# Overlapping consecutive scatter batches: split scatter semaphores, and tile-0 sums carried into the next batch's last tile

A Trainium2 kernel in raw Bass, reviewed for correctness before it was run.

## The reference

~~~python
import numpy as np
import jax
import jax.numpy as jnp
def _softmax(x, axis=-1):
    return jax.nn.softmax(x, axis=axis)
def _gelu(x):
    return jax.nn.gelu(x, approximate=True)
def _silu(x):
    return jax.nn.silu(x)
def _sigmoid(x):
    return jax.nn.sigmoid(x)
def _layernorm(x, axis=-1, eps=1e-05):
    m = jnp.mean(x, axis=axis, keepdims=True)
    v = jnp.var(x, axis=axis, keepdims=True)
    return (x - m) / jnp.sqrt(v + eps)
def _scatter_add(tgt, idx, src, axis=0):
    return tgt.at[idx].add(src)
def _segment_sum(src, seg, n):
    return jax.ops.segment_sum(src, seg, n)
kernel_name = 'mk_gnn_preln_d1_gnn_r64_02fad3'
def setup_inputs(seed: int=0):
    np.random.seed(seed)
    _w = jnp.asarray
    def _rec_inputs():
        import jax
        import jax.numpy as jnp
        _gk = jax.random.key(seed)
        x = -0.000929 + 1 * jax.random.normal(jax.random.fold_in(_gk, 1), (100000, 32), jnp.float32)
        src = jax.random.randint(jax.random.fold_in(_gk, 2), (25000,), 0, 100000, jnp.int32)
        dst = jax.random.randint(jax.random.fold_in(_gk, 3), (25000,), 0, 100000, jnp.int32)
        _o = jnp.argsort(dst, stable=True)
        src = src[_o]
        dst = dst[_o]
        edge_attr_4 = 0.00086875 + 0.999764 * jax.random.normal(jax.random.fold_in(_gk, 11), (25000, 4), jnp.float32)
        edge_attr_8 = jax.random.uniform(jax.random.fold_in(_gk, 12), (25000, 8), jnp.float32, 0.0, 1)
        return (x, src, dst, edge_attr_4, edge_attr_8)
    x, src, dst, edge_attr_4, edge_attr_8 = _rec_inputs()
    def _L0_gnn_setup():
        import jax, jax.numpy as jnp
        import numpy as np
        N = 512
        E = 8192
        MUL = 8
        NB = 8
        HR = 64
        NTP = 4 * MUL * MUL
        AVG_NEI = 16.0
        INV_SQRT3 = 1.0 / np.sqrt(3.0)
        ALPHA = 1.0 / np.sqrt(2.0 * MUL)
        key = jax.random.key(seed)
        ks = jax.random.split(key, 12)
        h = jax.random.normal(ks[0], (N, 4 * MUL), jnp.float32)
        edge_index = jax.random.randint(ks[1], (2, E), 0, N)
        edge_sh = jax.random.normal(ks[2], (E, 4), jnp.float32)
        edge_radial = jax.random.uniform(ks[3], (E, NB), jnp.float32)
        def lin(k, fi, fo):
            return (jax.random.normal(k, (fi, fo), jnp.float32) / np.sqrt(fi)).astype(jnp.float32)
        W1 = lin(ks[4], NB, HR)
        b1 = jnp.zeros((HR,), jnp.float32)
        W2 = lin(ks[5], HR, HR)
        b2 = jnp.zeros((HR,), jnp.float32)
        W3 = lin(ks[6], HR, NTP)
        b3 = jnp.zeros((NTP,), jnp.float32)
        Ws = jax.random.normal(ks[7], (MUL, MUL), jnp.float32)
        Wv = jax.random.normal(ks[8], (MUL, MUL), jnp.float32)
        return dict(h=h, edge_index=edge_index, edge_sh=edge_sh, edge_radial=edge_radial, n_atoms=N, W1=W1, b1=b1, W2=W2, b2=b2, W3=W3, b3=b3, Ws=Ws, Wv=Wv)
    _L0_gnn_all = _L0_gnn_setup()
    _L0_gnn_in = {k: v for k, v in _L0_gnn_all.items() if k in ('W1', 'b1', 'W2', 'b2', 'W3', 'b3', 'Ws', 'Wv')}
    del _L0_gnn_all
    return {'x': x, 'src': src, 'dst': dst, 'edge_attr_4': edge_attr_4, 'edge_attr_8': edge_attr_8, 'L0_gnn_W1': _L0_gnn_in['W1'], 'L0_gnn_b1': _L0_gnn_in['b1'], 'L0_gnn_W2': _L0_gnn_in['W2'], 'L0_gnn_b2': _L0_gnn_in['b2'], 'L0_gnn_W3': _L0_gnn_in['W3'], 'L0_gnn_b3': _L0_gnn_in['b3'], 'L0_gnn_Ws': _L0_gnn_in['Ws'], 'L0_gnn_Wv': _L0_gnn_in['Wv']}
def reference(x, src, dst, edge_attr_4, edge_attr_8, L0_gnn_W1, L0_gnn_b1, L0_gnn_W2, L0_gnn_b2, L0_gnn_W3, L0_gnn_b3, L0_gnn_Ws, L0_gnn_Wv):
    import jax
    import jax.numpy as jnp
    def _L0_gnn_ref(h, edge_index, edge_sh, edge_radial, n_atoms, W1, b1, W2, b2, W3, b3, Ws, Wv):
        import jax, jax.numpy as jnp
        import numpy as np
        N = 512
        E = 8192
        MUL = 8
        NB = 8
        HR = 64
        NTP = 4 * MUL * MUL
        AVG_NEI = 16.0
        INV_SQRT3 = 1.0 / np.sqrt(3.0)
        ALPHA = 1.0 / np.sqrt(2.0 * MUL)
        src, dst = (edge_index[0], edge_index[1])
        x = jax.nn.silu(edge_radial @ W1 + b1)
        x = jax.nn.silu(x @ W2 + b2)
        tpw = x @ W3 + b3
        P = MUL * MUL
        W00 = tpw[:, 0 * P:1 * P].reshape(-1, MUL, MUL)
        W110 = tpw[:, 1 * P:2 * P].reshape(-1, MUL, MUL)
        W01 = tpw[:, 2 * P:3 * P].reshape(-1, MUL, MUL)
        W10 = tpw[:, 3 * P:4 * P].reshape(-1, MUL, MUL)
        hs = h[:, :MUL]
        hv = h[:, MUL:].reshape(-1, MUL, 3)
        hs_e = hs[src]
        hv_e = hv[src]
        sh0 = edge_sh[:, 0]
        sh1 = edge_sh[:, 1:4]
        m0 = ALPHA * (jnp.einsum('eu,euw->ew', hs_e * sh0[:, None], W00) + INV_SQRT3 * jnp.einsum('eui,ei,euw->ew', hv_e, sh1, W110))
        m1 = ALPHA * (jnp.einsum('eu,ei,euw->ewi', hs_e, sh1, W01) + jnp.einsum('eui,euw->ewi', hv_e * sh0[:, None, None], W10))
        messages = jnp.concatenate([m0, m1.reshape(-1, 3 * MUL)], axis=-1)
        agg = jax.ops.segment_sum(messages, dst, num_segments=n_atoms) / np.sqrt(AVG_NEI)
        self0 = hs @ Ws / np.sqrt(MUL)
        self1 = jnp.einsum('nui,uw->nwi', hv, Wv) / np.sqrt(MUL)
        h_self = jnp.concatenate([self0, self1.reshape(-1, 3 * MUL)], axis=-1)
        return h_self + agg
    edge_index = jnp.stack([src, dst])
    h = jnp.maximum(_layernorm(x, axis=-1), 0.0)
    x = x + _L0_gnn_ref(h, edge_index, edge_attr_4, edge_attr_8, 100000, L0_gnn_W1, L0_gnn_b1, L0_gnn_W2, L0_gnn_b2, L0_gnn_W3, L0_gnn_b3, L0_gnn_Ws, L0_gnn_Wv)
    return x
_drawn_inputs = setup_inputs
def setup_inputs(seed=0):
    import zlib
    import numpy as np
    out = dict(_drawn_inputs(seed))
    spreads = {'L0_gnn_b1': (0.0, 0.8), 'L0_gnn_b2': (0.0, 2.0), 'L0_gnn_b3': (0.0, 2.0)}
    factors = {'edge_attr_4': 3.787,
     'edge_attr_8': 8.0,
     'L0_gnn_W1': 4.731,
     'L0_gnn_W2': 4.337,
     'L0_gnn_W3': 3.972,
     'L0_gnn_Ws': 8.0,
     'L0_gnn_Wv': 6.018}
    for name, (base, spread) in spreads.items():
        noise = np.random.default_rng([zlib.crc32(name.encode()), seed]).standard_normal(out[name].shape)
        drawn = base * np.exp(spread * noise) if base else spread * noise
        out[name] = jnp.asarray(drawn.astype(out[name].dtype))
    for name, factor in factors.items():
        out[name] = (out[name] * factor).astype(out[name].dtype)
    return out
~~~

## The kernel before

This version passed the check below.

Parts that the change does not touch are left out, as marked.

~~~python
import numpy as np
import concourse.bass as bass
from concourse import mybir
from contextlib import ExitStack
def gnn_layer(nc, x, src, dst, edge_sh, edge_radial, W1, b1, W2, b2, W3, b3, Ws, Wv, out):
    f32, bf16, i32 = mybir.dt.float32, mybir.dt.bfloat16, mybir.dt.int32
    ALU = mybir.AluOpType
    ACT = mybir.ActivationFunctionType
    X = mybir.AxisListType.X
    ds = bass.ds
    P = 128
    N, D = x.shape
    E = src.shape[0]
    MUL = Ws.shape[0]
    NB, HR = W1.shape
    NTP = W3.shape[1]
    EPS = 1e-5
    SCALE = float(1.0 / np.sqrt(2.0 * MUL) / np.sqrt(16.0))
    INV_SQRT3 = float(1.0 / np.sqrt(3.0))
    SELF = float(1.0 / np.sqrt(MUL))
    R = 16
    FULL = N // (P * R)
    CH = [(c * P * R, P, R) for c in range(FULL)]
# ... lines 24 to 28 left out
    NCH = len(CH)
    XS = 8
    DBODY = 8
    DLOOP = FULL // DBODY
    T = E // P
    TAIL = E - T * P
    UT, BT = 8, 4
    NU = T // UT
    NQ = 2 * NU + 1
    assert T + 1 == NU * UT + BT and TAIL > 0
    EARLY = NU // 2
    assert EARLY * 4 == FULL
    GT, GM, GL = 10, 17, 5
    GF = EARLY * GT + GM
    assert GF + GL * (NU // 2 - 1) + BT == T + 1
    DR = D + 1
    BW = BT * P
    HL = (NU // 2 - 2) // 2
    NS = 4
# ... lines 48 to 53 left out
    with ctx:
        def sb(name, shape, dt=f32):
            return ctx.enter_context(nc.sbuf_tensor(name, shape, dt))
        def sem(name):
            return ctx.enter_context(nc.semaphore(name))
# ... lines 59 to 105 left out
        x1 = sb("x1", [P, 4 * P])
        x2 = sb("x2", [P, 2, 4 * P])
        coef = sb("coef", [P, 2, UT, 6 * MUL])
        dotp = sb("dotp", [P, UT * 3 * MUL])
        prod = sb("prod", [P, BT, 6 * 64])
        red = sb("red", [P, BT, 4, MUL])
        outer = sb("outer", [P, BT, 3 * MUL])
        msg = sb("msg", [P, 2, BT, DR])
        dcol = sb("dcol", [P, NS, BT])
        dsq = sb("dsq", [P, BT * BW])
        eq = sb("eq", [P, 2, BT * BW])
        lcnt = sb("lcnt", [P, NS, BT])
        dmt_all = sb("dmt_all", [P, T + 1])
        first = sb("first", [P, BT])
        idx_f = sb("idx_f", [P, BT])
        idx_i = sb("idx_i", [P, NS, BT], i32)
        sums = sb("sums", [P, NS, BT * DR])
        ps = ctx.enter_context(nc.psum_tensor("ps", [P, 8 * 512], f32))
        def bank(b, n=1):
            return ps[:, b * 512:(b + n) * 512]
        psXT = [bank(0), bank(1)]
        psXC = [bank(2), bank(3)]
        psY = [bank(4), bank(5)]
        psV = [bank(6)[:, 0:R], bank(6)[:, R:2 * R]]
        psTP = [bank(0, 2), bank(2, 2)]
        psMLP = bank(7)
        psER = bank(6)[:, 0:P]
        psDT = bank(4)
        psSUM = bank(5)[:, 0:BT * DR]
        names = """selfw_zero zeroed w_loaded selfw_loaded selfw_scaled selfw_placed pool_const dve_const b3_split b3_placed
            spare_stored landed dst_pad dst_loaded dst_cast sh_loaded
            xsum_done xc_done xT_ready xT_copied xc_ready rs_done v_ready y_ready std_done rstd_done y_used o_done
            gsum_done gc_done gsq_done gvar_done gstd_done grstd_done h_done
            erT_ready erT_copied l1_ready x1_done l2_ready x2_done
            dot_done coef_done tp_ready prod_done red_done outer_done msg_done
            dcol_done dT_ready sq_done eq_done first_done idxf_done idx_done
            sum_ready sums_done scattered erlast_loaded dve_zero b3_scaled""".split()
        s = {n: sem(n) for n in names}
        x_loaded = [sem(f"x_loaded{i}") for i in range(XS)]
        stored = [sem(f"stored{i}") for i in range(XS)]
        src_loaded, src_pad, srclast_loaded = sem("src_loaded"), sem("src_pad"), sem("srclast_loaded")
        gathered = [sem(f"gathered{i}") for i in range(3)]
        er_loaded = [sem(f"er_loaded{i}") for i in range(2)]
        def rows(ap, c, base):
            _, p, r = CH[min(base, NCH - 1)]
            r0 = c * (P * R) if base < FULL else CH[base][0]
            return ap[ds(r0, p * r), :].rearrange("(p r) d -> p (r d)", p=p), p, r * D
        def unit_first(n):
            return GF + (n - EARLY - 1) * GL
        def unit_slot(odd):
            return 1 if odd else 2
        def unit_count(half, odd):
            return half * GL + (EARLY // 2 * GT + GL if odd else GL)
        block = ctx.enter_context(nc.Block())
        @block.sync
        def _(sp):
# ... lines 162 to 207 left out
            load_er(1, 1)
            sp.dma_start(er[2][:, 0:lt * NB], er_main[:, NU * UT * NB:T * NB]).then_inc(s["erlast_loaded"], 16)
            sp.dma_start(er[2][0:TAIL, lt * NB:(lt + 1) * NB], edge_radial[T * P:E, :]).then_inc(s["erlast_loaded"], 16)
            sp.dma_start(sh_all[0:TAIL, T * 4:T * 4 + 4], edge_sh[T * P:E, :]).then_inc(s["sh_loaded"], 16)
            sp.wait_ge(src_pad, 1)
# ... lines 213 to 243 left out
        def _(pool):
            pool.memset(ident[:, :], 0.0).then_inc(s["pool_const"], 1)
            pool.wait_ge(s["pool_const"], 1)
            pool.affine_select(out=ident[:, :], in_=ident[:, :], compare_op=ALU.not_equal, fill=1.0, base=0,
                               pattern=[[-1, P]], channel_multiplier=1).then_inc(s["pool_const"], 1)
            def gather(t, i, slot):
                pool.indirect_dma_start(xg[slot][:, i * D:(i + 1) * D], None, x,
                                        bass.IndirectOffsetOnAxis(ap=src_all[:, t:t + 1], axis=0))\
                    .then_inc(gathered[slot], 16)
            pool.wait_ge(src_loaded, 16)
            for n in range(EARLY):
                if n >= 2:
                    pool.wait_ge(s["gc_done"], n - 1)
                for i in range(GT):
                    gather(n * GT + i, i, n % 2)
                if n == 1:
                    pool.iota(rank_w[:, :], pattern=[[1, 1]], base=(127 + 63) << 23, channel_multiplier=-(1 << 23))\
                        .then_inc(s["pool_const"], 1)
                    pool.iota(trash_i[:, :], pattern=[[P, BT]], base=N, channel_multiplier=1).then_inc(s["pool_const"], 1)
                    pool.iota(dst_i[:, T:T + 1], pattern=[[1, 1]], base=N + (BT - 1) * P, channel_multiplier=1)\
                        .then_inc(s["dst_pad"], 1)
            pool.wait_ge(s["gc_done"], EARLY - 1)
            for i in range(GM):
                gather(EARLY * GT + i, i, 0)
            for i in range(GL):
                gather(GF + i, i, 2)
            pool.wait_ge(s["gc_done"], EARLY)
            for i in range(GL):
                gather(GF + GL + i, i, 1)
            def scatter(q, k):
                pool.wait_ge(s["idx_done"], q + 1)
                if k != 0:
                    pool.wait_ge(s["scattered"], q * 16 * BT)
                pool.nop(nofuse=True).then_inc(s["landed"], 1)
                for a in range(BT):
                    pool.indirect_dma_start(out, bass.IndirectOffsetOnAxis(ap=idx_i[:, k % NS, a:a + 1], axis=0),
                                            sums[:, k % NS, a * DR:a * DR + D], None, compute_op=ALU.add)\
                        .then_inc(s["scattered"], 16)
            def edge_pass(v):
                n, slot = EARLY + 3 + v, unit_slot(v % 2)
                t0 = unit_first(n)
                tiles = max(0, min(GL, T + 1 - t0))
                if tiles > 0:
                    if t0 + tiles > T:
                        pool.wait_ge(srclast_loaded, 16)
                    pool.wait_ge(s["gc_done"], n - 1)
                for k in range(4):
                    for i in range(k * tiles // 4, (k + 1) * tiles // 4):
                        gather(t0 + i, i, slot)
                    scatter(4 * v + k, 4 * v + k)
            for k in range(XS):
                pool.wait_ge(stored[k], 16 * len(range(k, NCH, XS)))
            pool.wait_ge(s["spare_stored"], 16)
            for v in range(NU // 2):
                edge_pass(v)
            scatter(NQ - 1, NQ - 1)
            pool.wait_ge(s["scattered"], NQ * 16 * BT)
        @block.scalar
        def _(act):
            def copy_xT(c, base):
                _, p, r = CH[base]
                n = r // 4 * P if base >= FULL else R * D
                act.wait_ge(s["xT_ready"], c + 1)
                if base >= 4:
                    act.wait_ge(s["xc_ready"], c - 3)
                act.activation(xTs[:, base // 2 % 2, 0:n], psXT[0][:, 0:n], ACT.Copy).then_inc(s["xT_copied"], 2)
            def relu_square(c, base):
                _, p, r = CH[base]
                n = r // 4 * P if base >= FULL else R * D
                if base % 2 == 0:
                    act.wait_ge(s["xc_ready"], c + 1)
                    centred = psXC[base // 2 % 2]
                else:
                    act.wait_ge(s["xT_ready"], c + 1)
                    centred = psXT[1]
                if base >= 2:
                    act.wait_ge(s["y_ready"], c - 1)
                if p < P:
                    n = p
                act.activation(sqT[:, base % 2, 0:n], centred[:, 0:n], ACT.Square)
                act.activation(rT[:, base % 2, 0:n], centred[:, 0:n], ACT.Relu).then_inc(s["rs_done"], 1)
            def node_std(c, base):
                _, p, r = CH[base]
# ... lines 327 to 329 left out
                act.activation(nstd[0:p, base % 2, 0:r], psV[base % 2][0:p, 0:r], ACT.Sqrt,
                               bias=epscol[0:p, :]).then_inc(s["std_done"], 1)
            def feat_square(n, w):
                act.wait_ge(s["gc_done"], n + 1)
                act.activation(gsq[:, 0:w * D], gc[:, 0:w * D], ACT.Square).then_inc(s["gsq_done"], 1)
            def feat_std(n, w):
                act.wait_ge(s["gvar_done"], n + 1)
                act.activation(gstd[:, 0:w], gvar[:, 0:w], ACT.Sqrt, bias=epscol[:, :], scale=1.0 / D)\
                   .then_inc(s["gstd_done"], 1)
            act.wait_ge(s["dve_const"], 1)
            act.activation(table_warm[:, :], epscol[:, :], ACT.Sqrt)
            def mlp_in(u, k):
                act.wait_ge(s["erT_ready"], u + 1)
                if k > 0:
                    act.wait_ge(s["l1_ready"], u)
                act.activation(erT[:, :], psER if k > 0 else psMLP[:, 0:P], ACT.Copy).then_inc(s["erT_copied"], 1)
            def mlp_one(u, k, w=4 * P):
                act.wait_ge(s["l1_ready"], u + 1)
                if k > 0:
                    act.wait_ge(s["l2_ready"], u)
                act.activation(x1[:, 0:w], psMLP[:, 0:w], ACT.Silu, bias=b1col[:, :]).then_inc(s["x1_done"], 1)
            def mlp_two(u, k, w=4 * P):
                act.wait_ge(s["l2_ready"], u + 1)
                if k > 1:
                    act.wait_ge(s["tp_ready"], 2 * u - 2)
                act.activation(x2[:, k % 2, 0:w], psMLP[:, 0:w], ACT.Silu, bias=b2col[:, :]).then_inc(s["x2_done"], 1)
            def dst_col(q, k):
                if k >= NS:
                    act.wait_ge(s["sq_done"], q - NS + 1)
                act.activation(dcol[:, k % NS, :], dst_f[:, ds(q * BT, BT)], ACT.Copy).then_inc(s["dcol_done"], 1)
            def node_step(c, base, i):
                if base < NCH and base % 2 == 0:
                    copy_xT(c, base)
                if 1 <= base <= NCH:
                    relu_square(c - 1, base - 1)
                if 2 <= base <= NCH + 1:
                    node_std(c - 2, base - 2)
                if 4 <= base < FULL:
                    n = 2 * i + base % 8 // 4 - 1
                    if base % 4 == 1:
                        feat_square(n, GT)
# ... lines 371 to 393 left out
            for c in range(FULL, NCH + 2):
                node_step(c, c, DLOOP)
            def copy_sums(q, k):
                act.wait_ge(s["sum_ready"], q + 1)
                if k >= NS:
                    act.wait_ge(s["landed"], q - NS + 2)
                act.activation(sums[:, k % NS, :], psSUM, ACT.Copy).then_inc(s["sums_done"], 1)
            def dst_square(q, k):
                act.wait_ge(s["dT_ready"], q + 1)
                act.wait_ge(s["dcol_done"], q + 1)
                if k >= 1:
                    act.wait_ge(s["eq_done"], q)
                for b in range(BT):
                    m = act.activation(dsq[:, b * BW:b * BW + (BT - b) * P], psDT[:, b * P:BW], ACT.Square,
                                       bias=dcol[:, k % NS, b:b + 1], scale=-1.0)
                m.then_inc(s["sq_done"], 1)
            def dst_equal(q, k):
                act.wait_ge(s["sq_done"], q + 1)
                if k >= 2:
                    act.wait_ge(s["sum_ready"], q - 1)
                if k >= NS:
                    act.wait_ge(s["idx_done"], q - NS + 1)
                e = eq[:, k % 2, :]
                act.activation(e.rearrange("p (b n) -> p b n", b=BT)[:, :, 0:P],
                               dsq[:, :].rearrange("p (b n) -> p b n", b=BT)[:, :, 0:P], ACT.Relu,
                               bias=onecol[:, :], scale=-4.0)
                for b in range(BT - 1):
                    o = slice(b * BW + P, b * BW + (BT - b) * P)
                    m = act.activation(e[:, o], dsq[:, o], ACT.Relu, bias=onecol[:, :], scale=-4.0,
                                       accum_out=lcnt[:, k % NS, b:b + 1])
                m.then_inc(s["eq_done"], 1)
            feat_std(EARLY, GM)
            act.wait_ge(s["w_loaded"], 16 * (2 + 8 + UT))
            mlp_one(0, 0)
            mlp_in(1, 1)
            mlp_two(0, 0)
            dst_square(0, 0)
            mlp_one(1, 1)
            dst_equal(0, 0)
            mlp_two(1, 1)
            def edge_pass(v, first, last):
                n = EARLY + 1 + v
                for h in range(2):
                    u, k = 2 * v + h, (h if first else h + 4)
                    q, kq = 2 * u, 2 * k
                    end = last and h == 1
                    if not end:
                        mlp_in(u + 2, k + 2)
                    if not (first and h == 0):
                        copy_sums(q - 1, kq - 1)
                    dst_square(q + 1, kq + 1)
                    if h == 0 and not first:
                        feat_std(n - 1, GL)
                    if not end:
                        mlp_one(u + 2, k + 2, 2 * P if last else 4 * P)
                        dst_col(q + 3, kq + 3)
                    dst_equal(q + 1, kq + 1)
                    if h == 1:
                        feat_square(n, BT if last else GL)
                    copy_sums(q, kq)
                    dst_square(q + 2, kq + 2)
                    if not end:
                        mlp_two(u + 2, k + 2, 2 * P if last else 4 * P)
                        dst_col(q + 4, kq + 4)
                    dst_equal(q + 2, kq + 2)
# ... lines 459 to 466 left out
        def _(pe):
# ... lines 468 to 511 left out
            def er_turn(u, k, slot, loads):
                if slot < 2:
                    pe.wait_ge(er_loaded[slot], 16 * loads)
                else:
                    pe.wait_ge(s["erlast_loaded"], 32)
                if k > 0:
                    pe.wait_ge(s["erT_copied"], u)
# ... lines 519 to 548 left out
            def dst_rows(q, k):
                pe.wait_ge(s["dcol_done"], q + 1)
                if k >= 1:
                    pe.wait_ge(s["sq_done"], q)
                else:
                    pe.wait_ge(s["y_used"], NCH - 1)
                for b in range(BT):
                    m = pe.transpose(psDT[:, b * P:(b + 1) * P], dcol[:, k % NS, b:b + 1].to_broadcast([P, P]), ident[:, :])
                m.then_inc(s["dT_ready"], 1)
            def node_step(c, base):
                if base < NCH:
                    transposes(c, base)
                if 1 <= base <= NCH and base % 2 == 1:
                    centre(c - 1, base - 1)
                if 2 <= base <= NCH + 1:
# ... lines 564 to 578 left out
                    node_step(i * DBODY + k, k + DBODY)
            for c in range(FULL, NCH + 2):
                node_step(c, c)
            def sum_batch(q, k):
                pe.wait_ge(s["msg_done"], q + 1)
                pe.wait_ge(s["eq_done"], q + 1)
                if k >= 1:
                    pe.wait_ge(s["sums_done"], q)
                for a in range(BT):
                    for b in [a] + list(range(a)):
                        o, n = b * BW + (a - b) * P, (DR if b == a else D)
                        m = pe.matmul(psSUM[:, a * DR:a * DR + n], eq[:, k % 2, o:o + P], msg[:, k % 2, b, 0:n],
                                      start=(b == a), stop=(b == a - 1 or a == 0))
                m.then_inc(s["sum_ready"], 1)
            er_turn(1, 1, 1, 1)
            layer2(0, 0)
            dst_rows(0, 0)
            pe.wait_ge(s["b3_placed"], 32)
            layer3(0, 0, 0)
            layer1(1, 1)
            layer2(1, 1)
            def edge_pass(v, first, last):
                for h in range(2):
                    u, k = 2 * v + h, (h if first else h + 4)
                    q, kq = 2 * u, 2 * k
                    end = last and h == 1
                    layer3(q + 1, kq + 1, u)
                    dst_rows(q + 1, kq + 1)
                    if not end:
                        er_turn(u + 2, k + 2, 2 if last else h, v + 2)
                    if not (first and h == 0):
                        sum_batch(q - 1, kq - 1)
                    if not end:
                        layer1(u + 2, k + 2, 2 if last else 4)
                    layer3(q + 2, kq + 2, u + 1)
                    dst_rows(q + 2, kq + 2)
                    sum_batch(q, kq)
                    if not end:
                        layer2(u + 2, k + 2, 2 if last else 4)
            edge_pass(0, True, False)
            with pe.Fori(1, NU // 2 - 1) as v:
                edge_pass(v, False, False)
            edge_pass(NU // 2 - 1, False, True)
            sum_batch(NQ - 2, NQ - 2)
            sum_batch(NQ - 1, NQ - 1)
        @block.vector
        def _(dve):
            dve.memset(onecol[:, :], 1.0)
            dve.memset(epscol[:, :], EPS).then_inc(s["dve_const"], 1)
            dve.memset(wself32[:, :], 0.0)
# ... lines 629 to 638 left out
            dve.memset(center[:, :], 0.0)
            dve.memset(ones3[:, :], 0.0).then_inc(s["dve_zero"], 1)
            dve.wait_ge(s["dve_zero"], 1)
            dve.memset(ones3[0:3, :], 1.0)
            for g in range(4):
                dve.memset(ones_g[g * D:(g + 1) * D, g:g + 1], 1.0 / D)
                m = dve.memset(center[g * D:(g + 1) * D, g * D:(g + 1) * D], -1.0 / D)
            m.then_inc(s["dve_zero"], 1)
            dve.wait_ge(s["dve_zero"], 2)
            dve.wait_ge(s["pool_const"], 2)
            dve.tensor_tensor(center[:, :], center[:, :], ident[:, :], ALU.add).then_inc(s["dve_const"], 1)
            def scale_weights():
                dve.wait_ge(s["w_loaded"], 16 * (2 + 8 + UT))
                for w in (w3blk, b3f):
# ... lines 653 to 655 left out
                    m = dve.tensor_scalar(v[:, :, MUL * MUL:2 * MUL * MUL], v[:, :, MUL * MUL:2 * MUL * MUL],
                                          SCALE * INV_SQRT3, None, ALU.mult)
                    m.then_inc(s["b3_scaled"], 1)
                dve.wait_ge(s["b3_scaled"], 2)
                dve.tensor_copy(b3rows[0:1, :], b3f[:, :]).then_inc(s["b3_scaled"], 1)
                dve.wait_ge(s["b3_scaled"], 3)
                dve.tensor_tensor(b3f[:, :], b3f[:, :], b3rows[0:1, :], ALU.subtract).then_inc(s["b3_scaled"], 1)
                dve.wait_ge(s["b3_scaled"], 4)
                dve.tensor_copy(b3mid[:, :], b3f[:, :]).then_inc(s["b3_scaled"], 1)
                dve.wait_ge(s["b3_scaled"], 5)
                dve.tensor_tensor(b3r[:, :], b3f[:, :], b3mid[:, :], ALU.subtract).then_inc(s["b3_scaled"], 1)
                dve.wait_ge(s["b3_scaled"], 6)
                dve.tensor_copy(b3lo[:, :], b3r[:, :]).then_inc(s["b3_split"], 1)
            def row_sums(c, base):
                _, p, r = CH[base]
                dve.wait_ge(x_loaded[base % XS], loaded_count(c, base))
                dve.tensor_reduce(nsum[0:p, base // 2 % 2, 0:r], xin[0:p, base % XS, 0:r * D].rearrange("p (r d) -> p r d", d=D),
                                  X, ALU.add).then_inc(s["xsum_done"], 2)
            def centre_rows(c, base):
                _, p, r = CH[base]
# ... lines 676 to 679 left out
                dve.scalar_tensor_tensor(out=xc[0:p, k, 0:r * D].rearrange("p (r d) -> p r d", d=D),
                                         in0=nsum[0:p, k, 0:r].rearrange("p (r a) -> p r a", a=1).to_broadcast([p, r, D]),
                                         scalar=-1.0 / D, in1=xin[0:p, base % XS, 0:r * D].rearrange("p (r d) -> p r d", d=D),
                                         op0=ALU.mult, op1=ALU.add).then_inc(s["xc_done"], 2)
            def loaded_count(c, base):
                if isinstance(c, int):
# ... lines 686 to 691 left out
            def node_scale(c, base):
# ... lines 693 to 698 left out
                dve.tensor_tensor(o, psY[base % 2][0:p, 0:r * D].rearrange("p (r d) -> p r d", d=D),
                                  nrstd[0:p, base % 2, 0:r].rearrange("p (r a) -> p r a", a=1).to_broadcast([p, r, D]),
                                  ALU.mult).then_inc(s["y_used"], 1)
            def node_add(c, base):
                _, p, r = CH[base]
                dve.wait_ge(s["y_used"], c + 1)
                dve.tensor_tensor(oc[0:p, base % XS, 0:r * D], oc[0:p, base % XS, 0:r * D], xin[0:p, base % XS, 0:r * D],
                                  ALU.add).then_inc(s["o_done"], 1)
            loop = {}
            def store_count(c, base):
# ... lines 709 to 713 left out
            def feat_sum(n, slot, count, w):
                dve.wait_ge(gathered[slot], count)
                dve.tensor_reduce(gsum[:, 0:w], gathered_rows(slot, w), X, ALU.add).then_inc(s["gsum_done"], 1)
            def feat_centre(n, slot, w):
                dve.wait_ge(s["gsum_done"], n + 1)
# ... lines 719 to 731 left out
            def feat_scale(n, t0, w):
                dve.wait_ge(s["grstd_done"], n + 1)
                dve.scalar_tensor_tensor(out=h_all[:, ds(t0 * D, w * D)].rearrange("p (t d) -> p t d", d=D),
                                         in0=gc[:, 0:w * D].rearrange("p (t d) -> p t d", d=D), scalar=0.0,
                                         in1=grstd[:, 0:w].rearrange("p (t a) -> p t a", a=1).to_broadcast([P, w, D]),
                                         op0=ALU.max, op1=ALU.mult).then_inc(s["h_done"], 1)
            def node_step(c, base, i):
                n = 2 * i + base % 8 // 4 - 1
# ... lines 740 to 774 left out
            dve.wait_ge(s["selfw_loaded"], 64)
            dve.tensor_scalar(wself32[:, :], wself32[:, :], SELF, None, ALU.mult).then_inc(s["selfw_scaled"], 1)
            for k in range(DBODY):
                node_step(k, k, 0)
# ... lines 779 to 790 left out
            dve.tensor_tensor(dmt_all[:, :].rearrange("p (q t) -> p q t", t=BT),
                              dst_f[:, :].rearrange("p (q t) -> p q t", t=BT),
                              trash[:, :].rearrange("p (a t) -> p a t", a=1).to_broadcast([P, NQ, BT]), ALU.subtract)
            with dve.Fori(1, DLOOP) as i:
                loop["i"] = i
# ... lines 796 to 799 left out
            def coefs(u, k, w=UT):
# ... lines 801 to 806 left out
                dve.tensor_tensor(dp, hv.rearrange("p t (u i) -> p t u i", i=3),
                                  sh[:, :, 1:4].rearrange("p t (a i) -> p t a i", a=1).to_broadcast([P, w, MUL, 3]),
                                  ALU.mult)
                m = dve.tensor_tensor(c[:, :, 0:MUL], hs, sh[:, :, 0:1].to_broadcast([P, w, MUL]), ALU.mult)
                m.then_inc(s["dot_done"], 1)
                dve.tensor_tensor(c[:, :, 3 * MUL:6 * MUL].rearrange("p t (i u) -> p t i u", i=3),
                                  hv.rearrange("p t (u i) -> p t i u", i=3),
                                  sh[:, :, 0:1].rearrange("p t (a i) -> p t a i", a=1).to_broadcast([P, w, 3, MUL]),
                                  ALU.mult)
                dve.tensor_copy(c[:, :, 2 * MUL:3 * MUL], hs)
                dve.wait_ge(s["dot_done"], u + 1)
                dve.tensor_reduce(c[:, :, MUL:2 * MUL], dp, X, ALU.add).then_inc(s["coef_done"], 1)
            def index_rank(q, k):
                dve.wait_ge(s["sums_done"], q + 1)
                rank = sums[:, k % NS, :].rearrange("p (t d) -> p t d", d=DR)[:, :, D]
                dve.scalar_tensor_tensor(out=first[:, :], in0=rank, scalar=rank_max[:, :], in1=dmt_all[:, ds(q * BT, BT)],
                                         op0=ALU.is_lt, op1=ALU.mult).then_inc(s["first_done"], 1)
            def index_later(q, k):
                dve.wait_ge(s["eq_done"], q + 1)
                dve.wait_ge(s["first_done"], q + 1)
                dve.scalar_tensor_tensor(out=idx_f[:, :], in0=lcnt[:, k % NS, :], scalar=0.5, in1=first[:, :],
                                         op0=ALU.is_lt, op1=ALU.mult).then_inc(s["idxf_done"], 1)
            def index_out(q, k):
                dve.wait_ge(s["idxf_done"], q + 1)
                dve.tensor_tensor(idx_i[:, k % NS, :], idx_f[:, :], trash[:, :], ALU.add).then_inc(s["idx_done"], 1)
            def products(q, k, u):
                r = k % 2
                w = psTP[k % 2].rearrange("p (t n) -> p t n", n=NTP)
                c = coef[:, k // 2 % 2, r * BT:(r + 1) * BT, :]
                dve.wait_ge(s["tp_ready"], q + 1)
                dve.wait_ge(s["coef_done"], u + 1)
                dve.tensor_tensor(prod[:, :, 0:192].rearrange("p t (g w) -> p t g w", w=MUL),
                                  w[:, :, 0:192].rearrange("p t (g w) -> p t g w", w=MUL),
                                  c[:, :, 0:24].rearrange("p t (g a) -> p t g a", a=1).to_broadcast([P, BT, 24, MUL]), ALU.mult)
                for i in range(3):
                    m = dve.tensor_tensor(prod[:, :, 192 + 64 * i:256 + 64 * i].rearrange("p t (g w) -> p t g w", w=MUL),
                                          w[:, :, 192:256].rearrange("p t (g w) -> p t g w", w=MUL),
                                          c[:, :, 24 + 8 * i:32 + 8 * i].rearrange("p t (g a) -> p t g a", a=1)
                                          .to_broadcast([P, BT, MUL, MUL]), ALU.mult)
                m.then_inc(s["prod_done"], 1)
            def sum_vectors(q, k):
                dve.wait_ge(s["prod_done"], q + 1)
                dve.tensor_reduce(red[:, :, :, :], prod[:, :, 128:384].rearrange("p t (g u w) -> p t g w u", u=MUL, w=MUL),
                                  X, ALU.add).then_inc(s["red_done"], 1)
            def sum_scalars(q, k):
                if k >= 2:
                    dve.wait_ge(s["sum_ready"], q - 1)
                dve.tensor_reduce(msg[:, k % 2, :, 0:MUL], prod[:, :, 0:128].rearrange("p t (u w) -> p t w u", w=MUL),
                                  X, ALU.add)
            def outer_product(q, k):
                dve.wait_ge(s["red_done"], q + 1)
                sh1 = sh_all[:, ds(q * (BT * 4), BT * 4)].rearrange("p (t k) -> p t k", k=4)[:, :, 1:4]
                dve.tensor_tensor(outer[:, :, :].rearrange("p t (w i) -> p t w i", i=3),
                                  red[:, :, 0, :].rearrange("p t (w a) -> p t w a", a=1).to_broadcast([P, BT, MUL, 3]),
                                  sh1.rearrange("p t (a i) -> p t a i", a=1).to_broadcast([P, BT, MUL, 3]), ALU.mult)\
                   .then_inc(s["outer_done"], 1)
            def vectors(q, k):
                dve.wait_ge(s["outer_done"], q + 1)
                dve.tensor_tensor(msg[:, k % 2, :, MUL:D].rearrange("p t (w i) -> p t w i", i=3),
                                  outer[:, :, :].rearrange("p t (w i) -> p t w i", i=3),
                                  red[:, :, 1:4, :].rearrange("p t i w -> p t w i"), ALU.add).then_inc(s["msg_done"], 1)
            dve.wait_ge(s["sh_loaded"], 32)
            def edge_pass(v, half, odd, first, last):
                n = EARLY + 1 + v
                fw = BT if last else GL
                was = EARLY * GT if first else unit_first(n - 1)
                ww = GM if first else GL
                slot = unit_slot(odd)
                count = 16 * (unit_count(half, odd) - (GL - BT if last else 0))
                for h in range(2):
                    u, ku = 2 * v + h, (h if first else h + 4)
                    dve.wait_ge(s["h_done"], n - 1 + h)
                    coefs(u, ku)
                    if first and h == 1:
                        index_rank(0, 0)
                        index_later(0, 0)
                        index_out(0, 0)
                    for r in range(2):
                        q, k = 2 * u + r, 2 * ku + r
                        ready = not first or h * r == 1
                        products(q, k, u)
                        if h == 1 and r == 0:
                            feat_sum(n, slot, count, fw)
                        if ready:
                            index_rank(q - 2, k - 2)
                        sum_vectors(q, k)
                        if h == 1 and r == 0:
                            feat_centre(n, slot, fw)
                        if ready:
                            index_later(q - 2, k - 2)
                        if h == 0 and r == 0 and not first:
                            feat_var(n - 1, ww)
                        sum_scalars(q, k)
                        if ready:
                            index_out(q - 2, k - 2)
                        outer_product(q, k)
                        if h == 0 and r == 1:
                            feat_rstd(n - 1, ww)
                        vectors(q, k)
                        if h == 0 and r == 1:
                            feat_scale(n - 1, was, ww)
            edge_pass(0, 0, 0, True, False)
            with dve.Fori(0, HL) as i:
                edge_pass(2 * i + 1, i, 1, False, False)
                edge_pass(2 * i + 2, i + 1, 0, False, False)
            v = NU // 2 - 1
            edge_pass(v, v // 2, 1, False, True)
            feat_var(NU, BT)
            feat_rstd(NU, BT)
            feat_scale(NU, NU * UT, BT)
            q = NQ - 1
            dve.wait_ge(s["h_done"], NU + 1)
            coefs(NU, NU, BT)
            products(q, q, NU)
            index_rank(q - 2, q - 2)
            sum_vectors(q, q)
            index_later(q - 2, q - 2)
            sum_scalars(q, q)
            index_out(q - 2, q - 2)
            outer_product(q, q)
            vectors(q, q)
            index_rank(q - 1, q - 1)
            index_later(q - 1, q - 1)
            index_out(q - 1, q - 1)
            index_rank(q, q)
            index_later(q, q)
            index_out(q, q)
_INS = ["x", "src", "dst", "edge_attr_4", "edge_attr_8", "L0_gnn_W1", "L0_gnn_b1", "L0_gnn_W2", "L0_gnn_b2",
        "L0_gnn_W3", "L0_gnn_b3", "L0_gnn_Ws", "L0_gnn_Wv"]
def kernel(**inputs):
    import numpy as _np
    import concourse.bacc as _bacc
    from concourse import mybir as _mybir
    from concourse.bass_utils import run_bass_kernel_spmd as _run
    nc = _bacc.Bacc("TRN2", target_bir_lowering=False, num_devices=1)
    arrays, args = {}, []
    for name in _INS:
        a = _np.ascontiguousarray(inputs[name])
        arrays[f"in_{name}_dram"] = a
        args.append(nc.dram_tensor(f"in_{name}_dram", a.shape, _mybir.dt.from_np(a.dtype), kind="ExternalInput").ap())
    n, d = inputs["x"].shape
    spare = 4 * 128
    args.append(nc.dram_tensor("out_dram", (n + spare, d), _mybir.dt.float32, kind="ExternalOutput").ap())
# ... lines 950 to 953 left out
~~~

## The change

The accumulate-scatter of a batch used to wait until all four tiles of the previous batch had landed. Now each batch issues its tile 3 first and its tile 0 last, so tile 3 of batch q can be in flight beside tile 0 of batch q-1. To keep those two tiles' destination rows disjoint, ScalarE compares tile 0 of batch q-1 with tile 3 of batch q (`csq`, `ceq`, `ccnt`). VectorE saves the active tile-0 sums in `carry` and sends matched rows to the trash row, and TensorE adds `ceq`ᵀ·`carry` into tile 3's sum.

~~~diff
--- before.py
+++ after.py
@@ -114,8 +114,12 @@
         dcol = sb("dcol", [P, NS, BT])
         dsq = sb("dsq", [P, BT * BW])
         eq = sb("eq", [P, 2, BT * BW])
         lcnt = sb("lcnt", [P, NS, BT])
+        csq = sb("csq", [P, P])
+        ceq = sb("ceq", [P, 2, P])
+        ccnt = sb("ccnt", [P, NS, 1])
+        carry = sb("carry", [P, 2, D])
         dmt_all = sb("dmt_all", [P, T + 1])
         first = sb("first", [P, BT])
         idx_f = sb("idx_f", [P, BT])
         idx_i = sb("idx_i", [P, NS, BT], i32)
@@ -138,9 +142,9 @@
             gsum_done gc_done gsq_done gvar_done gstd_done grstd_done h_done
             erT_ready erT_copied l1_ready x1_done l2_ready x2_done
             dot_done coef_done tp_ready prod_done red_done outer_done msg_done
             dcol_done dT_ready sq_done eq_done first_done idxf_done idx_done
-            sum_ready sums_done scattered erlast_loaded dve_zero b3_scaled""".split()
+            sum_ready sums_done scattered scattered_last idxc_done carry_done erlast_loaded dve_zero b3_scaled""".split()
         s = {n: sem(n) for n in names}
         x_loaded = [sem(f"x_loaded{i}") for i in range(XS)]
         stored = [sem(f"stored{i}") for i in range(XS)]
         src_loaded, src_pad, srclast_loaded = sem("src_loaded"), sem("src_pad"), sem("srclast_loaded")
@@ -270,16 +274,22 @@
             pool.wait_ge(s["gc_done"], EARLY)
             for i in range(GL):
                 gather(GF + GL + i, i, 1)
             def scatter(q, k):
+                def tile(a, signal):
+                    pool.indirect_dma_start(out, bass.IndirectOffsetOnAxis(ap=idx_i[:, k % NS, a:a + 1], axis=0),
+                                            sums[:, k % NS, a * DR:a * DR + D], None, compute_op=ALU.add)\
+                        .then_inc(signal, 16)
                 pool.wait_ge(s["idx_done"], q + 1)
                 if k != 0:
-                    pool.wait_ge(s["scattered"], q * 16 * BT)
+                    pool.wait_ge(s["scattered"], q * 16 * (BT - 1))
+                tile(BT - 1, s["scattered"])
+                if k != 0:
+                    pool.wait_ge(s["scattered_last"], q * 16)
                 pool.nop(nofuse=True).then_inc(s["landed"], 1)
-                for a in range(BT):
-                    pool.indirect_dma_start(out, bass.IndirectOffsetOnAxis(ap=idx_i[:, k % NS, a:a + 1], axis=0),
-                                            sums[:, k % NS, a * DR:a * DR + D], None, compute_op=ALU.add)\
-                        .then_inc(s["scattered"], 16)
+                for a in range(BT - 2, 0, -1):
+                    tile(a, s["scattered"])
+                tile(0, s["scattered_last"])
             def edge_pass(v):
                 n, slot = EARLY + 3 + v, unit_slot(v % 2)
                 t0 = unit_first(n)
                 tiles = max(0, min(GL, T + 1 - t0))
@@ -296,9 +306,10 @@
             pool.wait_ge(s["spare_stored"], 16)
             for v in range(NU // 2):
                 edge_pass(v)
             scatter(NQ - 1, NQ - 1)
-            pool.wait_ge(s["scattered"], NQ * 16 * BT)
+            pool.wait_ge(s["scattered"], NQ * 16 * (BT - 1))
+            pool.wait_ge(s["scattered_last"], NQ * 16)
         @block.scalar
         def _(act):
             def copy_xT(c, base):
                 _, p, r = CH[base]
@@ -354,9 +365,9 @@
                     act.wait_ge(s["tp_ready"], 2 * u - 2)
                 act.activation(x2[:, k % 2, 0:w], psMLP[:, 0:w], ACT.Silu, bias=b2col[:, :]).then_inc(s["x2_done"], 1)
             def dst_col(q, k):
                 if k >= NS:
-                    act.wait_ge(s["sq_done"], q - NS + 1)
+                    act.wait_ge(s["sq_done"], q - NS + 2)
                 act.activation(dcol[:, k % NS, :], dst_f[:, ds(q * BT, BT)], ACT.Copy).then_inc(s["dcol_done"], 1)
             def node_step(c, base, i):
                 if base < NCH and base % 2 == 0:
                     copy_xT(c, base)
@@ -402,8 +413,10 @@
                 act.wait_ge(s["dT_ready"], q + 1)
                 act.wait_ge(s["dcol_done"], q + 1)
                 if k >= 1:
                     act.wait_ge(s["eq_done"], q)
+                if k >= 1:
+                    act.activation(csq[:, :], psDT[:, BW - P:BW], ACT.Square, bias=dcol[:, (k - 1) % NS, 0:1], scale=-1.0)
                 for b in range(BT):
                     m = act.activation(dsq[:, b * BW:b * BW + (BT - b) * P], psDT[:, b * P:BW], ACT.Square,
                                        bias=dcol[:, k % NS, b:b + 1], scale=-1.0)
                 m.then_inc(s["sq_done"], 1)
@@ -416,8 +429,11 @@
                 e = eq[:, k % 2, :]
                 act.activation(e.rearrange("p (b n) -> p b n", b=BT)[:, :, 0:P],
                                dsq[:, :].rearrange("p (b n) -> p b n", b=BT)[:, :, 0:P], ACT.Relu,
                                bias=onecol[:, :], scale=-4.0)
+                if k >= 1:
+                    act.activation(ceq[:, k % 2, :], csq[:, :], ACT.Relu, bias=onecol[:, :], scale=-4.0,
+                                   accum_out=ccnt[:, (k - 1) % NS, :])
                 for b in range(BT - 1):
                     o = slice(b * BW + P, b * BW + (BT - b) * P)
                     m = act.activation(e[:, o], dsq[:, o], ACT.Relu, bias=onecol[:, :], scale=-4.0,
                                        accum_out=lcnt[:, k % NS, b:b + 1])
@@ -587,9 +603,14 @@
                 for a in range(BT):
                     for b in [a] + list(range(a)):
                         o, n = b * BW + (a - b) * P, (DR if b == a else D)
                         m = pe.matmul(psSUM[:, a * DR:a * DR + n], eq[:, k % 2, o:o + P], msg[:, k % 2, b, 0:n],
-                                      start=(b == a), stop=(b == a - 1 or a == 0))
+                                      start=(b == a), stop=(b == a - 1 and (a < BT - 1 or k == 0) or a == 0))
+                if k >= 1:
+                    pe.wait_ge(s["carry_done"], q)
+                    a = BT - 1
+                    m = pe.matmul(psSUM[:, a * DR:a * DR + D], ceq[:, k % 2, :], carry[:, (k - 1) % 2, :],
+                                  start=False, stop=True)
                 m.then_inc(s["sum_ready"], 1)
             er_turn(1, 1, 1, 1)
             layer2(0, 0)
             dst_rows(0, 0)
@@ -825,10 +846,21 @@
                 dve.wait_ge(s["eq_done"], q + 1)
                 dve.wait_ge(s["first_done"], q + 1)
                 dve.scalar_tensor_tensor(out=idx_f[:, :], in0=lcnt[:, k % NS, :], scalar=0.5, in1=first[:, :],
                                          op0=ALU.is_lt, op1=ALU.mult).then_inc(s["idxf_done"], 1)
-            def index_out(q, k):
+            def index_carry(q, k):
                 dve.wait_ge(s["idxf_done"], q + 1)
+                dve.scalar_tensor_tensor(out=carry[:, k % 2, :], in0=idx_f[:, 0:1].to_broadcast([P, D]), scalar=-0.5,
+                                         in1=sums[:, k % NS, 0:D], op0=ALU.is_lt, op1=ALU.mult).then_inc(s["carry_done"], 1)
+                dve.wait_ge(s["eq_done"], q + 2)
+                dve.wait_ge(s["carry_done"], q + 1)
+                dve.scalar_tensor_tensor(out=idx_f[:, 0:1], in0=ccnt[:, k % NS, :], scalar=0.5, in1=idx_f[:, 0:1],
+                                         op0=ALU.is_lt, op1=ALU.mult).then_inc(s["idxc_done"], 1)
+            def index_out(q, k, last=False):
+                if last:
+                    dve.wait_ge(s["idxf_done"], q + 1)
+                else:
+                    dve.wait_ge(s["idxc_done"], q + 1)
                 dve.tensor_tensor(idx_i[:, k % NS, :], idx_f[:, :], trash[:, :], ALU.add).then_inc(s["idx_done"], 1)
             def products(q, k, u):
                 r = k % 2
                 w = psTP[k % 2].rearrange("p (t n) -> p t n", n=NTP)
@@ -879,8 +911,9 @@
                     coefs(u, ku)
                     if first and h == 1:
                         index_rank(0, 0)
                         index_later(0, 0)
+                        index_carry(0, 0)
                         index_out(0, 0)
                     for r in range(2):
                         q, k = 2 * u + r, 2 * ku + r
                         ready = not first or h * r == 1
@@ -895,8 +928,10 @@
                         if ready:
                             index_later(q - 2, k - 2)
                         if h == 0 and r == 0 and not first:
                             feat_var(n - 1, ww)
+                        if ready:
+                            index_carry(q - 2, k - 2)
                         sum_scalars(q, k)
                         if ready:
                             index_out(q - 2, k - 2)
                         outer_product(q, k)
@@ -920,18 +955,20 @@
             products(q, q, NU)
             index_rank(q - 2, q - 2)
             sum_vectors(q, q)
             index_later(q - 2, q - 2)
+            index_carry(q - 2, q - 2)
             sum_scalars(q, q)
             index_out(q - 2, q - 2)
             outer_product(q, q)
             vectors(q, q)
             index_rank(q - 1, q - 1)
             index_later(q - 1, q - 1)
+            index_carry(q - 1, q - 1)
             index_out(q - 1, q - 1)
             index_rank(q, q)
             index_later(q, q)
-            index_out(q, q)
+            index_out(q, q, True)
 _INS = ["x", "src", "dst", "edge_attr_4", "edge_attr_8", "L0_gnn_W1", "L0_gnn_b1", "L0_gnn_W2", "L0_gnn_b2",
         "L0_gnn_W3", "L0_gnn_b3", "L0_gnn_Ws", "L0_gnn_Wv"]
 def kernel(**inputs):
     import numpy as _np
~~~

## The check

The check is the build for the chip, then a run in the instruction-level simulator with its race detector on. The run must end, and the outputs must be finite and agree with the reference within bounds. The ways it can end:

A. it passes
B. a data race: two accesses to the same memory (SBUF, PSUM or DRAM) that nothing orders, a PSUM bank conflict among them
C. a semaphore race: a wait that different increments can meet, or an increment or clear that is not ordered with a wait and can change what the wait sees
D. deadlock or hang: instructions wait on each other for ever, whether the build finds the cycle, the simulator stops, or the run times out
E. NaN or inf turns up in an output or on the way
F. wrong values: finite, but they differ from the reference by more than the check allows
G. a read of memory that was never written or still holds another tile's data, or an access out of bounds
H. the build refuses the kernel: no space, an operand or instruction that the hardware rules do not allow, or a check of the builder such as low-precision accumulation
I. the chip stops the program with an error

## The review, before the run

**Rows in `out`.** Batch q's tile 3 waits for `scattered >= q*16*(BT-1)`. Exactly 48q increments have been issued by then, so tiles 1 to 3 of every earlier batch have landed. Only tile 0 of q-1 can be in flight.
- A tile-0 row with `ccnt >= 1` gets `idx_f = 0` and goes to trash row N+p. Tile 3's trash rows are N+384+p, and so is the padding of the last tile, so these are disjoint.
- Tiles 2, 1 and 0 wait for `scattered_last >= q*16`, again every increment issued so far.
- The final waits are 49·48 and 49·16, which match the 49 batches.

**Sum arithmetic.** `idx_f` is `dst - trash <= -1` for an active row, otherwise 0. So `is_lt -0.5` selects exactly the rows that tile 0 would have written, and non-first or later-matched rows carry zero. In tile 3 one row per destination is written (no later tile in its batch), and it receives the carry once. The carry matmul covers D columns, so the rank column is untouched.

**PSUM.** The a=3 group starts at b=3, which sets its columns' bits. The carry matmul has `start=False` and adds to them. `stop` now falls on the carry matmul for k>=1 and on b=2 for k=0. `sum_ready` is attached to the last matmul.

**Buffer reuse.**
- `dcol`: slot q-4 is now also read by `dst_square(q-3)`. The wait became `q - NS + 2`, which is that square's count. For `dst_col(q+3)` it asks for q+1, and for `dst_col(q+4)` q+2; both squares come earlier in ScalarE order.
- `csq`: rewritten after `eq_done >= q`; read after `sq_done`, which is incremented by a later instruction of the same engine.
- `ceq[k%2]`: rewritten after `sum_ready >= q-1`, so after `sum_batch(q-2)`.
- `ccnt`: `dst_equal(q)` reuses q-5's slot. Its wait `idx_done >= q-3` puts it after `index_carry(q-5)`.
- `carry[k%2]`: `index_carry(q+2)` follows `sums_done >= q+3`, so `sum_batch(q+1)` has finished reading.
- `sums` and `idx_i`: `landed` now follows both scatter waits, so `q - NS + 2` still means batch q-4 has landed.
- `idx_f`: `carry_done` separates the read from the in-place write, and `index_out` waits for `idxc_done`. The last batch has no successor and uses `idxf_done`.
- Loop parity: k and q agree modulo 4 in every pass, so all slots match.

**Deadlock.** The new edge is `sum_batch(j)` waiting for `carry(j-1)`, computed in VectorE step j+1.
- That step needs `layer3(j+1)`, which TensorE issues before `sum_batch(j)`, and `copy_sums(j-1)`, which is earlier.
- `eq_done >= q+2` needs `dst_equal(q+1)`, which ScalarE issues before `copy_sums(q)`.
- In the first pass `carry(0)` comes at h=1, needing only `copy_sums(0)` and `dst_equal(1)`.
- In the loop, `carry(4v-2)` precedes `feat_rstd(n-1)`, so `copy_sums(4v-1)` standing before `feat_std(n-1)` is safe.

**Least trusted place: ScalarE's tail, which is not shown.** VectorE now reaches `index_carry(46)` only after `feat_rstd(NU, BT)`, which needs ScalarE's `feat_std(NU, BT)`. `sum_batch(47)` needs that carry. If the tail put `copy_sums(NQ-2)` before `feat_std(NU)`, the kernel would now hang, although that order worked before. VectorE's tail starts with `feat_var(NU)` and `feat_rstd(NU)`, so `feat_std` first is the natural order.

**Rest.** The comparisons are exact for integers below 2^24 or differ by at least 1 before squaring. The new tiles cost under 2 KiB per partition. Operand shapes follow forms already used here (`to_broadcast`, `[P,1]` bias, `accum_out`). Every new buffer is written before its first read; k=0 skips the carry.

Chances: A 0.76, B 0.05, C 0.02, D 0.10, E 0.01, F 0.03, G 0.01, H 0.02, I 0.00.

Forecast: A

## The result

The version passed the check. It also gave the right result on a Trainium2 chip.

## An earlier try

An earlier version of this change failed with a data race:

~~~text
RaceCondition: Single-core race (core 0)
WRITE(idx_f) without proper synchronization with prior op READ(idx_f) which is DVE instruction #346, but this WRITE is only synchronized with DVE instructions through #345.
Prior Instruction I-3632 : DVE TensorScalarPtr wait:S[idxf_done]>=1 out=[dt.float32@carry_set:[[64, 128], [1, 32]]] in=[dt.float32@idx_f_set:[[4, 128], [0, 32]], -0.5, dt.float32@sums_set:[[528, 128], [1, 32]]] op0=AluOpType.is_lt reverse0=False op1=AluOpType.mult reverse1=False apply_transpose=False is_tensor_scalar_addr=False is_scalar_tensor_tensor=True is_tensor_tensor_scan=False negate_second_output=False  update:S[carry_done]++1
Current Instruction I-3634 : DVE TensorScalarPtr wait:S[eq_done]>=2 out=[dt.float32@idx_f_set:[[4, 128], [1, 1]]] in=[dt.float32@ccnt_set:[[4, 128], [1, 1]], 0.5, dt.float32@idx_f_set:[[4, 128], [1, 1]]] op0=AluOpType.is_lt reverse0=False op1=AluOpType.mult reverse1=False apply_transpose=False is_tensor_scalar_addr=False is_scalar_tensor_tensor=True is_tensor_tensor_scan=False negate_second_output=False  update:S[idxc_done]++1
~~~

From that version to this one:

~~~diff
--- before.py
+++ after.py
@@ -846,18 +846,19 @@
                 dve.wait_ge(s["eq_done"], q + 1)
                 dve.wait_ge(s["first_done"], q + 1)
                 dve.scalar_tensor_tensor(out=idx_f[:, :], in0=lcnt[:, k % NS, :], scalar=0.5, in1=first[:, :],
                                          op0=ALU.is_lt, op1=ALU.mult).then_inc(s["idxf_done"], 1)
             def index_carry(q, k):
                 dve.wait_ge(s["idxf_done"], q + 1)
                 dve.scalar_tensor_tensor(out=carry[:, k % 2, :], in0=idx_f[:, 0:1].to_broadcast([P, D]), scalar=-0.5,
                                          in1=sums[:, k % NS, 0:D], op0=ALU.is_lt, op1=ALU.mult).then_inc(s["carry_done"], 1)
                 dve.wait_ge(s["eq_done"], q + 2)
+                dve.wait_ge(s["carry_done"], q + 1)
                 dve.scalar_tensor_tensor(out=idx_f[:, 0:1], in0=ccnt[:, k % NS, :], scalar=0.5, in1=idx_f[:, 0:1],
                                          op0=ALU.is_lt, op1=ALU.mult).then_inc(s["idxc_done"], 1)
             def index_out(q, k, last=False):
                 if last:
                     dve.wait_ge(s["idxf_done"], q + 1)
                 else:
                     dve.wait_ge(s["idxc_done"], q + 1)
                 dve.tensor_tensor(idx_i[:, k % NS, :], idx_f[:, :], trash[:, :], ALU.add).then_inc(s["idx_done"], 1)
             def products(q, k, u):
~~~

## Which parts matter

Each of these was run through the same check:

- the change without its part at lines 274 to 300 (from `pool.wait_ge(s["idx_done"], q + 1)`) of the kernel before: passed the check
- the change without its part at lines 358 to 420 (from `act.wait_ge(s["sq_done"], q - NS + 1)`) of the kernel before: read memory that it had not written, or went out of bounds ("RuntimeError: Attempt to read data for sbuf tensor ccnt (id: 71) accessed memory that's uninitialized")

## Why

**`idx_f`, read and then written in place.** `index_carry` reads `idx_f[:, 0:1]` to build `carry`, then a second VectorE instruction overwrites that column. The earlier try had only `dve.wait_ge(s["eq_done"], q + 2)` between the two. The detector refused it: the write was "only synchronized with DVE instructions through #345", and the read was #346. Program order on one engine did not count as ordering here. `dve.wait_ge(s["carry_done"], q + 1)` is the whole difference between that version and this one, so this point is decided by runs.

**The ScalarE part.** Without it the check stopped on a read of `ccnt` that was "uninitialized". The part is therefore needed. That run stopped too early to say anything about the new `dcol` wait, or about values.

**The scatter split.** With the old scatter order kept, the rest of the change also passed. The carry path is therefore consistent with the stricter order, and only the split lets tile 3 of one batch overlap tile 0 of the one before. In the new code each wait asks for every increment issued so far on its semaphore: `q * 16 * (BT - 1)` on `scattered` and `q * 16` on `scattered_last`. No partial count from a younger DMA can meet it. Waiting on one shared semaphore for a partial count would lose that property (not run).

**Reuse of `sums`.** The `landed` nop stands after both waits. `copy_sums(q)` waits for `landed >= q - NS + 2`, so batch q-4 has landed entirely. With the nop before the `scattered_last` wait, tile 0 of that batch could still be reading its slot (not run).

**PSUM.** All four groups of `psSUM` lie in one bank. The Trainium skill's page "PSUM — Partial Sum Buffer" states that a starting matmul clears the written bits over the whole bank in the quadrants it touches. The carry matmul uses `start=False` and targets `a = BT - 1`, the group opened last, so its bits are still set and it adds. Aimed at tile 0's columns, it would find the bits cleared by later groups and overwrite the sum (not run).

**Counts.** `index_carry` runs for batches 0 and 1 in the first pass, 2 to 45 in the later passes, and 46 and 47 in the tail: 48 times. `index_out` runs 49 times. The last call passes `True` and waits for `idxf_done`. Waiting there for a 49th `idxc_done` would never end (not run).

**Deadlock.** On VectorE, `index_carry(4v-2)` stands before `feat_rstd(n - 1)` in a loop pass. On ScalarE, `copy_sums(4v-1)` stands before `feat_std(n - 1)`. TensorE's `sum_batch(4v-1)` waits for that carry, which VectorE computes before it needs the standard deviation. Moving `index_carry(4v-2)` behind `feat_rstd(n - 1)` would close a cycle (not run). The tail of ScalarE is left out above; the run ended, so its order is compatible.

**What is not settled.** `setup_inputs` sorts `dst`. Suppose a tile-0 row had a match in tile 3 of the next batch. The equal edges between them would normally also put that destination in tile 1 of its own batch. `lcnt` would then already have made the row inactive. The exception, in a partition-major layout, needs a run of nearly 190 equal edges, and 25000 random edges over 100000 nodes make that very unlikely. So a non-zero entry of `ceq` probably never met a non-zero row of `carry`, and an error in those values could stay hidden. The comparisons and signs read as correct, but no run shown isolates a match. Nor does any run show how the detector judges two overlapping indirect scatters that share rows.

## On a chip

The Trainium skill's page "DMA: Bandwidth & Descriptors" states that another DMA's write to the same bytes is lost when it lands between an accumulating DMA's read and its write, so the overlap of tile 0 and the next tile 3 needs disjoint rows; with shared rows the result would depend on timing. The version gave the right result on a Trainium2 chip, which supports disjointness for these inputs. No run shown uses inputs built so that an active tile-0 row matches the next tile 3.

## The review in hindsight

The forecast was right. The step that bears on the evidence is "`carry_done` separates the read from the in-place write": it names exactly the line that the earlier try lacked. The scatter counts, the `landed` argument and the PSUM bits were worked from code lines and agree with the result.

The place named as least trusted, the ScalarE tail, lies in left-out lines. The review worked out which order there would hang and gave a reason for the safe one; the finished run confirms that the tail does not hang.

One real gap: under "Sum arithmetic" the review argues that the carry is added once, but it does not ask whether the check's inputs ever produce a match. The line `dst = dst[_o]` in the reference, read with `lcnt`, shows that they very probably do not. The arithmetic argument therefore rests on reading alone, and a pass says little about it.

## What to carry to other kernels

When an instruction updates in place a buffer that the previous instruction on the same engine only read, put a wait on the reader's completion between them; here the detector refused program order alone. When overlapping accumulating DMAs, give each group that is waited for separately its own semaphore and wait for every increment issued on it, and show that the rows in flight together are disjoint. Then ask whether the test inputs reach the new path at all, because a pass proves little about a term that is always zero.
